# Layer-normed WKV time mixing, channel mixing and top-2 routed expert feed-forward

A Trainium2 kernel in raw Bass, and a series of changes to it. Each change is traced through the code, then its result is given.

The first part runs 8 chunks of 512 tokens through `pipeline`, which staggers each engine's steps by lags and puts the middle turns in a `Fori`; it ends with top-2 routing that scatters rows into one DRAM region per expert. VectorE then builds a table of 72 slots of 128 rows, and `rounds` takes these as 36 pairs through 6 rotating buffers: SP loads rows, TensorE and ScalarE compute, VectorE weighs, and GpSimd scatters results to `res_d`. The result of a token's lower-numbered expert goes to the first `TOKENS` rows and that of the higher-numbered one to the second. SP loads both halves back into `o_all`, and VectorE and GpSimd add them to `x_all`, the lower half first. Every ordering between engines is an explicit semaphore count, by 1 for compute and by 16 for a DMA.

## The inputs

The reference program's inputs, by name, type and shape:

~~~text
L0_attn_x: float32 [16, 256, 128]
L0_attn_ln1_g: float32 [128]
L0_attn_ln1_b: float32 [128]
L0_attn_Wk: float32 [128, 128]
L0_attn_Wv: float32 [128, 128]
L0_attn_Wr: float32 [128, 128]
L0_attn_Wo: float32 [128, 128]
L0_attn_time_decay: float32 [128]
L0_attn_time_first: float32 [128]
L0_attn_mix_k: float32 [128]
L0_attn_mix_v: float32 [128]
L0_attn_mix_r: float32 [128]
L0_attn_ln2_g: float32 [128]
L0_attn_ln2_b: float32 [128]
L0_attn_Wfk: float32 [128, 512]
L0_attn_Wfv: float32 [512, 128]
L0_attn_Wfr: float32 [128, 128]
L0_ffn_w12: float32 [8, 512, 128]
L0_ffn_w3: float32 [8, 128, 256]
L0_ffn_gate_w: float32 [8, 128]
~~~

## The kernel

This version passes the check below. Parts that the changes do not touch are left out, as marked.

~~~python
import concourse.bass as bass
from concourse import mybir
from concourse.alu_op_type import AluOpType as ALU
from contextlib import ExitStack
F32 = mybir.dt.float32
BF16 = mybir.dt.bfloat16
I32 = mybir.dt.int32
U32 = mybir.dt.uint32
ACT = mybir.ActivationFunctionType
B, L, D = 16, 256, 128
P = 128
TOKENS = B * L
TILES = TOKENS // P
TPC = 4
CT = TPC * P
BPC = CT // L
CHUNKS = TILES // TPC
FFN = 4 * D
FB = FFN // P
E, H = 8, 256
LN_EPS = 1e-5
WKV_EPS = 1e-8
VEC = {n: i for i, n in enumerate(
    ["ln1_g", "ln1_b", "mix_k", "mix_v", "mix_r", "ln2_g", "ln2_b", "time_decay", "time_first"])}
WOFF = {}
# ... lines 26 to 29 left out
WCOLS = _at
TOPK = 2
ROW = D + 2
REGION = TOKENS + P
EW = 2 * H + 2 * D
SLOTS = TOKENS * TOPK // P + E
IDLE = E
RESULTS = TOKENS * TOPK
PAIRS = SLOTS // 2
BUFS = 6
NOWHERE = 2 * RESULTS
def build(nc, x_in, w_in, v_in, experts_in, out):
    ctx = ExitStack()
    with ctx:
        def sb(name, shape, dt=F32):
            return ctx.enter_context(nc.sbuf_tensor(name, shape, dt))
        def bank(name):
            return ctx.enter_context(nc.psum_tensor(name, [P, CT], F32))
        def sem(name):
            return ctx.enter_context(nc.semaphore(name))
# ... lines 50 to 69 left out
        rden = sb("rden", [P, CT]); gated = sb("gated", [P, CT]); rw = sb("rw", [P, CT])
        x2 = sb("x2", [P, TPC, D]); z2 = sb("z2", [P, TPC, D])
        yn = sb("yn", [P, BPC, L + 1]); ysum = sb("ysum", [P, BPC, L])
        trr = sb("trr", [P, CT]); hr = sb("hr", [P, FB, CT]); kk = sb("kk", [P, FB, CT])
        ffn = sb("ffn", [P, CT]); x3 = sb("x3", [P, TPC, D]); xm = sb("xm", [P, TPC, D]); xmT = sb("xmT", [P, CT])
        rows_of = [sb(f"rows{n}", [P, TPC, TOPK, ROW]) for n in range(2)]
        pad = sb("pad", [P, ROW])
        tri = sb("tri", [P, P], BF16); ones = sb("ones", [P, P], BF16)
        rev = sb("rev", [P, TPC, E]); region = sb("region", [P, TPC, E]); token_no = sb("token_no", [P, TILES])
        sc = sb("sc", [P, TPC, E]); eq = sb("eq", [P, TPC, E]); low = sb("low", [P, TOPK, TPC]); higher = sb("higher", [P, TOPK, TPC])
        best = sb("best", [P, TOPK, TPC]); hot = sb("hot", [P, TOPK, TPC, E]); both = sb("both", [P, TPC, E], BF16)
        gap = sb("gap", [P, TPC]); egap = sb("egap", [P, TPC]); esum = sb("esum", [P, TPC]); prob = sb("prob", [P, TPC, TOPK])
        seen = sb("seen", [P, E], BF16); chunk_seen = sb("chunk_seen", [P, E], BF16)
        spot = sb("spot", [P, TPC, E]); spots = sb("spots", [P, TOPK, TPC, E]); pos_of = [sb(f"pos{n}", [P, TOPK, TPC], U32) for n in range(2)]
        total = sb("total", [P, E]); total_i = sb("total_i", [P, E], I32)
        ntile_i = sb("ntile_i", [P, E], I32); ntile = sb("ntile", [P, E]); cum = sb("cum", [P, E])
        ones_e = sb("ones_e", [P, E]); slot_no = sb("slot_no", [P, SLOTS])
        past = sb("past", [P, SLOTS, E]); past_tiles = sb("past_tiles", [P, SLOTS, E])
        slot_e = sb("slot_e", [P, SLOTS]); slot_first = sb("slot_first", [P, SLOTS])
        slot_row = sb("slot_row", [P, SLOTS], I32); slot_w = sb("slot_w", [P, SLOTS], I32)
        pair_slot = sb("pair_slot", [P, BUFS, PAIRS // BUFS]); used = sb("used", [P, TOPK, BUFS, PAIRS // BUFS])
        rounds_used = sb("rounds_used", [P, TOPK, BUFS]); last_scatter = sb("last_scatter", [P, TOPK, BUFS], I32)
        w_exp = sb("w_exp", [P, E * EW])
# ... lines 93 to 100 left out
        rows_d = nc.dram_tensor("rows_d", [E * REGION + IDLE * P, ROW], F32, kind="Internal").ap()
        res_d = nc.dram_tensor("res_d", [RESULTS, D], F32, kind="Internal").ap()
        p_up = [ctx.enter_context(nc.psum_tensor(f"p_up{n}", [P, 2, CT], F32)) for n in range(2)]
        p_h = [p_up[0][:, 0, :], p_up[0][:, 1, :]]; p_k = p_up[1][:, 0, :]; p_v = p_up[1][:, 1, :]
        p_tr = bank("p_tr"); p_r = bank("p_r"); p_tok = bank("p_tok"); p_f = bank("p_f")
        names = """x_first x_second x_rest weights_in vecs_in zeroed ident_ready halves ew_ready ew2_ready decay_ready
        ln1_stats ln1_moments ln1_var ln1_rstd z1_ready nm1_ready nm2_ready y1_ready z1_T xn_ready
        r_done k_done v_done exp_done gate_r gate_r1 ekv_ready num_ready den_ready den_eps rden_ready gated_ready rw_ready
        wo_done x2_ready res_ready ln2_stats ln2_moments ln2_var ln2_rstd z2_ready z2_T yn_ready ysum_ready
        rr_done trr_ready fk_done relu_done kk_ready fv_done ffn_ready x3_ready mix_rest_ready w_mixed
        ln3_stats x3_kept ln3_moments ln3_var ln3_rstd xm_ready xm_T xmT_ready scores_done stored
        pads consts scores_in picking both_ready gap_ready egap_ready
        esum_ready prob1 prob2 chunk_seen_ready seen_ready rank_done spot_ready spots_ready pos_ready rows_copied labelled order_known
        dispatched idle_filled pad_filled total_done total_int table_steps table_w table_row table_used z1_wait_taken y1_wait_taken experts_in
        xg_T xgT_ready up_done tanh_ready gate_h_ready hid_ready down_done
        yo_ready""".split() + [f"o_in{k}_{c}" for k in range(TOPK) for c in range(CHUNKS)]\
            + ["lower_added", "lower_added_pool", "higher_added"]
        names += [f"{n}{b}" for n in ("xg_loaded", "scattered") for b in range(BUFS)]
        S = {n: sem(n) for n in names}
        def W(n):
            a, b = WOFF[n]
            return w_sb[:, a:b]
        def V(n):
            return vec[:, VEC[n]:VEC[n] + 1]
        def is_last(c):
            return isinstance(c, int) and c == CHUNKS - 1
        def after_dispatched(eng, c):
            if not is_last(c):
                after(eng, "dispatched", 16 * TPC * TOPK * c)
        def after(eng, name, count):
            if isinstance(count, int) and count <= 0:
                return
            eng.wait_ge(S[name], count)
        def upto(count):
            return min(count, CHUNKS) if isinstance(count, int) else count
        LN1_GROUPS = [(0, 1), (1, 2), (2, 5), (5, CHUNKS)]
        def after_ln1(eng, c):
            group = [n for n, (first, last) in enumerate(LN1_GROUPS) if not isinstance(c, int) or first <= c < last][-1]
            eng.wait_ge(S["nm1_ready"], group + 1)
        def tiles(c):
            return slice(c * TPC, (c + 1) * TPC)
        def tiles_of(c):
            return bass.ds(c * TPC, TPC)
        block = ctx.enter_context(nc.Block())
        def pipeline(eng, steps):
            lags = [lag for _, lag in steps]
            first, last = min(lags), CHUNKS - 1 + max(lags)
            lo, hi = max(lags) + 1, CHUNKS - 1 + min(lags)
            def turn(i):
                for step, lag in steps:
                    if not isinstance(i, int) or 0 <= i - lag < CHUNKS:
                        step(i - lag)
            for i in range(first, lo):
                turn(i)
            with eng.Fori(lo, hi + 1) as i:
                turn(i)
            for i in range(hi + 1, last + 1):
                turn(i)
        def rounds(eng, steps, first_round):
            lags = [lag for _, lag in steps]
            last_round = (PAIRS - 1 + min(lags) - (BUFS - 1)) // BUFS
            def turn(r, u):
                for step, lag in steps:
                    if not isinstance(r, int) or 0 <= r * BUFS + u - lag < PAIRS:
                        off, place = divmod(u - lag, BUFS)
                        step(r * BUFS + (u - lag), r + off, place)
            for i in range(min(lags), first_round * BUFS):
                turn(i // BUFS, i % BUFS)
            with eng.Fori(first_round, last_round + 1) as r:
                for u in range(BUFS):
                    turn(r, u)
            for i in range((last_round + 1) * BUFS, PAIRS + max(lags)):
                turn(i // BUFS, i % BUFS)
        def fill_pads(eng, experts):
            for e in experts:
                n = eng.value_load(total_i[0:1, e:e + 1], min_val=0, max_val=TOKENS)
                eng.dma_start(rows_d[bass.ds(n + e * REGION, P), :], pad[:, :]).then_inc(S["pad_filled"], 16)
        DVE_CHUNKS = 5
        def add_result(eng, k, c, done):
            eng.wait_ge(S[f"o_in{k}_{c}"], 16)
            eng.tensor_tensor(x_all[:, tiles(c), :], x_all[:, tiles(c), :], o_all[:, k, tiles(c), :], ALU.add).then_inc(S[done], 1)
        @block.sync
        def _(sp):
            sp.dma_start(x_all[:, 0:TPC, :], x_in[:, 0:TPC, :]).then_inc(S["x_first"], 16)
            sp.dma_start(x_all[:, TPC:2 * TPC, :], x_in[:, TPC:2 * TPC, :]).then_inc(S["x_second"], 16)
            sp.dma_start(x_all[:, 2 * TPC:, :], x_in[:, 2 * TPC:, :]).then_inc(S["x_rest"], 16)
            def keep(c):
                after(sp, "x3_ready", c + 1)
                sp.dma_start(x_all[:, tiles_of(c), :], x3[:, :, :]).then_inc(S["x3_kept"], 16)
            pipeline(sp, [(keep, 0)])
            sp.wait_ge(S["total_int"], 1)
            sp.wait_ge(S["pads"], 3)
            fill_pads(sp, range(0, E, 2))
            def first_rows(q):
                return [nc.values_load(slot_row[0:1, bass.ds(q * 2 + n, 1)], engines=(mybir.EngineType.SP,),
                                       min_val=0, max_val=E * REGION + (IDLE - 1) * P) for n in range(2)]
            sp.wait_ge(S["table_row"], 1)
            early = [first_rows(q) for q in range(2)]
            sp.wait_ge(S["pad_filled"], 16 * E)
            sp.wait_ge(S["idle_filled"], 16)
            sp.wait_ge(S["dispatched"], 16 * TILES * TOPK)
            def load(q, r, u):
                first_row = early[q] if isinstance(q, int) and q < len(early) else first_rows(q)
                after(sp, "yo_ready", q - BUFS + 1)
                for n in range(2):
                    sp.dma_start(xg[u][:, n, :], rows_d[bass.ds(first_row[n], P), :]).then_inc(S[f"xg_loaded{u}"], 16)
            rounds(sp, [(load, 0)], 1)
            sp.wait_ge(S["table_used"], 1)
            for k in range(TOPK):
                written = [nc.values_load(last_scatter[0:1, k, u:u + 1], engines=(mybir.EngineType.SP,), min_val=32,
                                          max_val=32 * PAIRS // BUFS) for u in range(BUFS)]
                for u in range(BUFS):
                    sp.wait_ge(S[f"scattered{u}"], written[u])
                res_v = res_d[k * TOKENS:(k + 1) * TOKENS, :].rearrange("(p t) d -> p t d", p=P)
                for c in range(CHUNKS):
                    sp.dma_start(o_all[:, k, tiles(c), :], res_v[:, tiles(c), :]).then_inc(S[f"o_in{k}_{c}"], 16)
        @block.gpsimd
        def _(pool):
# ... lines 219 to 224 left out
            pool.affine_select(out=ident[:, :], in_=ident[:, :], compare_op=ALU.not_equal, fill=1.0, base=0,
                               pattern=[[-1, P]], channel_multiplier=1).then_inc(S["ident_ready"], 1)
            pool.memset(ones[:, :], 1.0).then_inc(S["consts"], 1)
            pool.memset(tri[:, :], 1.0).then_inc(S["consts"], 1)
            pool.memset(pad[:, :], 0.0).then_inc(S["pads"], 1)
            pool.wait_ge(S["pads"], 1)
            pool.memset(pad[:, D:D + 1].bitcast(I32), NOWHERE).then_inc(S["pads"], 1)
            pool.memset(ones_e[:, :], 1.0).then_inc(S["consts"], 1)
            pool.wait_ge(S["consts"], 2)
            pool.affine_select(out=tri[:, :], in_=tri[:, :], compare_op=ALU.is_gt, fill=0.0, base=0,
                               pattern=[[1, P]], channel_multiplier=-1).then_inc(S["consts"], 1)
            small = dict(channel_multiplier=0, allow_small_or_imprecise_dtypes=True)
            pool.iota(rev[:, :, :], pattern=[[0, TPC], [-1, E]], base=E, **small).then_inc(S["consts"], 1)
            pool.iota(region[:, :, :], pattern=[[0, TPC], [REGION, E]], base=0, **small).then_inc(S["consts"], 1)
            pool.iota(slot_no[:, :], pattern=[[1, SLOTS]], base=0, **small).then_inc(S["consts"], 1)
            pool.iota(pair_slot[:, :, :], pattern=[[2, BUFS], [2 * BUFS, PAIRS // BUFS]], base=0, **small).then_inc(S["consts"], 1)
            pool.iota(token_no[:, :], pattern=[[1, TILES]], base=0, channel_multiplier=TILES,
                      allow_small_or_imprecise_dtypes=True).then_inc(S["consts"], 1)
            pool.wait_ge(S["pads"], 2)
            pool.memset(pad[:, D + 1:D + 2], 0.0).then_inc(S["pads"], 1)
            pool.wait_ge(S["halves"], 1)
            def ln1_power(n):
                first, last = LN1_GROUPS[n]
                part = slice(first * TPC, last * TPC)
                pool.wait_ge(S["ln1_var"], last)
                pool.tensor_tensor(rs1[:, :, part], var1[:, :, part], neg_half[:, :, part], ALU.pow).then_inc(S["ln1_rstd"], 1)
                pool.wait_ge(S["ln1_rstd"], n + 1)
                pool.tensor_tensor(nm1[:, :, part], rs1[:, :, part],
                                   neg1[:, part].rearrange("p (o t) -> p o t", o=1).to_broadcast([P, 2, (last - first) * TPC]),
                                   ALU.mult).then_inc(S["nm1_ready"], 1)
            for n in range(len(LN1_GROUPS) - 1):
                ln1_power(n)
            def last_ln1_power(c):
                if isinstance(c, int) and c == 0:
                    ln1_power(len(LN1_GROUPS) - 1)
            def ln2_power(c):
                after(pool, "ln2_var", c + 1)
                after(pool, "z2_ready", c)
                pool.tensor_tensor(rs2[:, :], var2[:, :], neg_half[:, 0, 0:TPC], ALU.pow).then_inc(S["ln2_rstd"], 1)
                after(pool, "ln2_rstd", c + 1)
                pool.tensor_tensor(nm2[:, :], rs2[:, :], neg2[:, :], ALU.mult).then_inc(S["nm2_ready"], 1)
            def add_residual(c):
                after(pool, "x2_ready", c + 1)
                pool.tensor_tensor(x_all[:, tiles_of(c), :], x_all[:, tiles_of(c), :], x2[:, :, :], ALU.add)\
                    .then_inc(S["res_ready"], 1)
            def gate_sums(c):
                after(pool, "gate_r1", c + 1)
                after(pool, "num_ready", c + 1)
                after(pool, "rw_ready", c)
                pool.tensor_tensor(gated[:, :], tr[:, :], num[:, :], ALU.mult).then_inc(S["gated_ready"], 1)
            def add_ffn(c):
                after(pool, "ffn_ready", c + 1)
                after(pool, "res_ready", c + 1)
                after(pool, "x3_kept", 16 * c)
                after(pool, "xm_ready", c)
                pool.tensor_tensor(x3[:, :, :], ffn[:, :].rearrange("p (t d) -> p t d", t=TPC),
                                   x_all[:, tiles_of(c), :], ALU.add).then_inc(S["x3_ready"], 1)
            def shift_sum(c):
                after(pool, "yn_ready", c + 1)
                after(pool, "fk_done", FB * c)
                pool.tensor_tensor(ysum[:, :, :], yn[:, :, 1:L + 1], yn[:, :, 0:L], ALU.add)\
                    .then_inc(S["ysum_ready"], 1)
            def ln3_power(c):
                after(pool, "ln3_var", c + 1)
                after(pool, "xm_ready", c)
                pool.tensor_tensor(rs3[:, :], var3[:, :], neg_half[:, 0, 0:TPC], ALU.pow).then_inc(S["ln3_rstd"], 1)
            def dispatch(c, tiles):
                if 0 in tiles:
                    after(pool, "rows_copied", c + 1)
                    after(pool, "labelled", c + 1)
                    after(pool, "prob2", c + 1)
                    after(pool, "pos_ready", c + 1)
                for t in tiles:
                    for k in range(TOPK):
                        row = pos_of[is_last(c)][:, k, t:t + 1]
                        pool.indirect_dma_start(
                            out=rows_d[:, :], out_offset=bass.IndirectOffsetOnAxis(ap=row, axis=0),
                            in_=rows_of[is_last(c)][:, t, k, :], in_offset=None, bounds_check=c + E * REGION, oob_is_err=False)\
                            .then_inc(S["dispatched"], 16)
            def dispatch_first(c):
                dispatch(c, [0, 1])
            def dispatch_second(c):
                dispatch(c, [2, 3])
            pipeline(pool, [(add_ffn, 3), (shift_sum, 2), (add_residual, 2), (ln3_power, 3), (last_ln1_power, 2),
                            (dispatch_first, 4), (ln2_power, 1), (dispatch_second, 4), (gate_sums, 0)])
            def scatter(q, r, u):
                after(pool, "yo_ready", q + 1)
                for n in range(2):
                    row = result_row[u][:, n:n + 1]
                    pool.indirect_dma_start(
                        out=res_d[:, :], out_offset=bass.IndirectOffsetOnAxis(ap=row, axis=0),
                        in_=yo[u][:, n, :], in_offset=None, bounds_check=q + RESULTS, oob_is_err=False)\
                        .then_inc(S[f"scattered{u}"], 16)
            rounds(pool, [(scatter, 0)], 0)
            pool.wait_ge(S["x3_kept"], 16 * CHUNKS)
            for c in range(DVE_CHUNKS, CHUNKS):
                add_result(pool, 0, c, "lower_added_pool")
            for u in range(BUFS):
                pool.wait_ge(S[f"scattered{u}"], 32 * PAIRS // BUFS)
        @block.scalar
        def _(act):
            act.dma_start(vec[:, :], v_in).then_inc(S["vecs_in"], 16)
            act.dma_start(w_sb[:, :], w_in).then_inc(S["weights_in"], 16)
            act.dma_start(w_exp[:, :], experts_in).then_inc(S["experts_in"], 16)
            act.wait_ge(S["pads"], 3)
            act.dma_start(rows_d[E * REGION:, :].rearrange("(k p) w -> p k w", p=P),
                          pad[:, :].rearrange("p (o w) -> p o w", o=1).to_broadcast([P, IDLE, ROW])).then_inc(S["idle_filled"], 16)
            act.wait_ge(S["vecs_in"], 16)
            act.activation(ew[:, 0:1], V("time_decay"), ACT.Exp).then_inc(S["ew_ready"], 1)
            act.wait_ge(S["ew_ready"], 1)
            act.activation(ew[:, 1:2], ew[:, 0:1], ACT.Exp, scale=-1.0).then_inc(S["ew2_ready"], 1)
            act.wait_ge(S["zeroed"], 2)
            act.wait_ge(S["ew2_ready"], 1)
            dv = decay[:, :].rearrange("p (b l) -> p b l", b=BPC)
            act.activation(dv[:, :, 1:L], dv[:, :, 1:L], ACT.Identity, bias=ew[:, 1:2]).then_inc(S["decay_ready"], 1)
            mix = vec[:, VEC["mix_k"]:VEC["mix_k"] + 3]
            act.activation(rest_mix[:, :], mix, ACT.Copy, scale=-1.0, bias=1.0).then_inc(S["mix_rest_ready"], 1)
            act.wait_ge(S["mix_rest_ready"], 1)
            act.wait_ge(S["weights_in"], 16)
            for n, w in enumerate(["Wk", "Wv", "Wr"]):
                act.activation(w_mix[:, n, 0, :], W(w), ACT.Copy, scale=mix[:, n:n + 1])
                act.activation(w_mix[:, n, 1, :], W(w), ACT.Copy, scale=rest_mix[:, n:n + 1]).then_inc(S["w_mixed"], 1)
            act.activation(wfv_half[:, :], W("Wfv"), ACT.Copy, scale=0.5).then_inc(S["w_mixed"], 1)
            def normed_x(c):
                after(act, "z1_T", c + 1)
                after(act, "r_done", c)
                act.activation(xn[:, :, 1:L + 1], p_tr[:, :].rearrange("p (b l) -> p b l", b=BPC), ACT.Identity,
                               bias=V("ln1_b"), scale=V("ln1_g")).then_inc(S["xn_ready"], 1)
            def first_apply(c):
                after_ln1(act, c)
                after(act, "z1_T", c)
                after(act, "z1_wait_taken", c)
                act.activation(z1_wait[:, :], V("mix_k"), ACT.Copy).then_inc(S["z1_wait_taken"], 1)
                for t in range(TPC):
                    xt = x_all[:, bass.ds(c * TPC + t, 1), :].rearrange("p o d -> p (o d)")
                    last = act.activation(z1[:, t, :], xt, ACT.Identity, scale=rs1[:, 1, bass.ds(c * TPC + t, 1)],
                                          bias=nm1[:, 1, bass.ds(c * TPC + t, 1)])
                last.then_inc(S["z1_ready"], 1)
            def first_norm(c):
                after_ln1(act, c)
                after(act, "x2_ready", c)
                after(act, "y1_wait_taken", c)
                act.activation(y1_wait[:, :], V("mix_k"), ACT.Copy).then_inc(S["y1_wait_taken"], 1)
                for t in range(TPC):
                    xt = x_all[:, bass.ds(c * TPC + t, 1), :].rearrange("p o d -> p (o d)")
                    last = act.activation(y1[:, t, :], xt, ACT.Identity, scale=rs1[:, 0, bass.ds(c * TPC + t, 1)],
                                          bias=nm1[:, 0, bass.ds(c * TPC + t, 1)])
                last.then_inc(S["y1_ready"], 1)
            def second_apply(c):
                after(act, "nm2_ready", c + 1)
                after(act, "z2_T", c)
                for t in range(TPC):
                    last = act.activation(z2[:, t, :], x2[:, t, :], ACT.Identity, scale=rs2[:, t:t + 1], bias=nm2[:, t:t + 1])
                last.then_inc(S["z2_ready"], 1)
            def exps(c):
                after(act, "k_done", c + 1)
                after(act, "den_ready", c)
                pk = p_k[:, :].rearrange("p (b l) -> p b l", b=BPC)
                act.activation(ek[:, :, 0:1], pk[:, :, 0:1], ACT.Exp, bias=V("time_first"))
                act.activation(ek[:, :, 1:L], pk[:, :, 1:L], ACT.Exp).then_inc(S["exp_done"], 1)
            def tanh_r(c):
                after(act, "r_done", c + 1)
                after(act, "gated_ready", c)
                act.activation(tr[:, :], p_r[:, :], ACT.Tanh, scale=0.5).then_inc(S["gate_r"], 1)
                after(act, "gate_r", c + 1)
                act.activation(tr[:, :], tr[:, :], ACT.Copy, bias=1.0).then_inc(S["gate_r1"], 1)
            def normed_y(c):
                after(act, "z2_T", c + 1)
                after(act, "ysum_ready", c)
                after(act, "rr_done", c)
                act.activation(yn[:, :, 1:L + 1], p_tr[:, :].rearrange("p (b l) -> p b l", b=BPC), ACT.Identity,
                               bias=V("ln2_b"), scale=V("ln2_g")).then_inc(S["yn_ready"], 1)
            def gate_y(c):
                after(act, "rr_done", c + 1)
                after(act, "ffn_ready", c)
                act.activation(trr[:, :], p_tok[:, :], ACT.Tanh, scale=0.5).then_inc(S["trr_ready"], 1)
            def relu(f):
                def step(c):
                    after(act, "fv_done", FB * (c - 1) + f + 1)
                    after(act, "fk_done", FB * c + f + 1)
                    act.activation(hr[:, f, :], p_h[f % 2][:, :], ACT.Relu, scale=0.5).then_inc(S["relu_done"], 1)
                return step
            def square(f):
                def step(c):
                    after(act, "relu_done", FB * c + f + 1)
                    act.activation(kk[:, f, :], hr[:, f, :], ACT.Square).then_inc(S["kk_ready"], 1)
                return step
            def normed_m(c):
                after(act, "xm_T", c + 1)
                after(act, "scores_done", c)
                act.activation(xmT[:, :], p_tr[:, :], ACT.Copy).then_inc(S["xmT_ready"], 1)
            def copy_rows(c):
                after(act, "xm_ready", c + 1)
                after_dispatched(act, c)
                twice = xm[:, :, :].rearrange("p t (o d) -> p t o d", o=1).to_broadcast([P, TPC, TOPK, D])
                act.activation(rows_of[is_last(c)][:, :, :, 0:D], twice, ACT.Copy).then_inc(S["rows_copied"], 1)
            def gap_exp(c):
                after(act, "gap_ready", c + 1)
                after(act, "prob2", c)
                act.activation(egap[:, :], gap[:, :], ACT.Exp).then_inc(S["egap_ready"], 1)
# ... lines 425 to 433 left out
            def tanh(q, _, u):
                after(act, "up_done", q + 1)
                after(act, "gate_h_ready", q)
                act.activation(th[:, :, :], p_up[u % 2][:, :, 0:H], ACT.Tanh, scale=0.5).then_inc(S["tanh_ready"], 1)
            def turned_rows(q, _, u):
                after(act, "xg_T", q + 1)
                after(act, "up_done", q - 1)
                act.activation(xgT[u % 2][:, :, :], p_tr[:, 0:2 * P].rearrange("p (n m) -> p n m", n=2), ACT.Copy)\
                    .then_inc(S["xgT_ready"], 1)
            def expert_weights(q, _, u):
                act.load(loaded, slot_w[0:1, bass.ds(q * 2, 2)])
                for n in range(2):
                    first_col = act.snap(loaded[n], min_val=0, max_val=(E - 1) * EW)
                    act.activation(w_up[u % 2][:, n, :], w_exp[:, bass.ds(first_col, 2 * H)], ACT.Copy)
# ... lines 448 to 457 left out
            def warm_up(products, unread):
                for _ in range(products):
                    pe.matmul(unread[:, :], ident[:, :], W("Wfk"), start=True, stop=True)
            warm_up(1, p_f)
            pe.wait_ge(S["w_mixed"], 4)
            def turn_tiles(src, done):
                for t in range(TPC):
                    mm = pe.transpose(p_tr[:, t * P:(t + 1) * P], src[:, t, :], ident[:, :])
                mm.then_inc(S[done], 1)
            def turn_x(c):
                after(pe, "z1_ready", c + 1)
                after(pe, "xmT_ready", c - 3)
                if isinstance(c, int):
                    after(pe, "yn_ready", c - 2)
                    after(pe, "xn_ready", c)
                turn_tiles(z1, "z1_T")
            def project(n, p_out, done, guards):
                def step(c):
                    after(pe, "xn_ready", c + 1)
                    for name, count in guards(c):
                        after(pe, name, count)
                    o = p_out[:, :].rearrange("p (b l) -> p b l", b=BPC)
                    pe.matmul(o, w_mix[:, n, 0, :], xn[:, :, 1:L + 1], start=True, stop=False)
                    pe.matmul(o, w_mix[:, n, 1, :], xn[:, :, 0:L], start=False, stop=True).then_inc(S[done], 1)
                return step
# ... lines 483 to 485 left out
            def attn_out(c):
                after(pe, "rw_ready", c + 1)
                after(pe, "trr_ready", c)
                for t in range(TPC):
                    mm = pe.matmul(p_tok[:, t * P:(t + 1) * P], rw[:, t * P:(t + 1) * P], W("Wo"),
                                   start=True, stop=True)
                mm.then_inc(S["wo_done"], 1)
            def turn_y(c):
                after(pe, "z2_ready", c + 1)
                after(pe, "xn_ready", upto(c + 3))
                if isinstance(c, int):
                    after(pe, "xmT_ready", c - 1)
                turn_tiles(z2, "z2_T")
            def gate_in(c):
                after(pe, "yn_ready", c + 1)
                after(pe, "x2_ready", c + 1)
                for t in range(TPC):
                    tile = yn[:, t // 2, 1 + (t % 2) * P:1 + (t % 2 + 1) * P]
                    mm = pe.matmul(p_tok[:, t * P:(t + 1) * P], tile, W("Wfr"), start=True, stop=True)
                mm.then_inc(S["rr_done"], 1)
            def ffn_in(f):
                def step(c):
                    after(pe, "ysum_ready", c + 1)
                    after(pe, "relu_done", FB * c + f - 1)
                    pe.matmul(p_h[f % 2][:, :], W("Wfk")[:, f * P:(f + 1) * P],
                              ysum[:, :, :].rearrange("p b l -> p (b l)"), start=True, stop=True)\
                        .then_inc(S["fk_done"], 1)
                return step
# ... lines 514 to 563 left out
            def turn_rows(q, r, u):
                after(pe, f"xg_loaded{u}", r * 32 + 32)
                after(pe, "xgT_ready", q)
                for n in range(2):
                    mm = pe.transpose(p_tr[:, n * P:(n + 1) * P], xg[u][:, n, 0:D], ident[:, :])
                mm.then_inc(S["xg_T"], 1)
            def up(q, _, u):
                after(pe, "xgT_ready", q + 1)
                for n in range(2):
                    for h in range(2 * H // P):
                        mm = pe.matmul(p_up[u % 2][:, n, h * P:(h + 1) * P], w_up[u % 2][:, n, h * P:(h + 1) * P],
                                       xgT[u % 2][:, n, :], start=True, stop=True)
                mm.then_inc(S["up_done"], 1)
# ... lines 577 to 589 left out
        def _(dve):
# ... lines 591 to 612 left out
            def ln1_group(n):
                first, last = LN1_GROUPS[n]
                if last - first == 1:
                    ln1(first)
                else:
                    with dve.Fori(first, last) as c:
                        ln1(c)
            for n in range(len(LN1_GROUPS) - 1):
                ln1_group(n)
            def last_ln1(c):
                if isinstance(c, int) and c == 0:
                    ln1_group(len(LN1_GROUPS) - 1)
# ... lines 625 to 637 left out
            def invert(c):
                after(dve, "den_eps", c + 1)
                dve.reciprocal(rden[:, :], den[:, :]).then_inc(S["rden_ready"], 1)
            def receptance(c):
                after(dve, "gated_ready", c + 1)
                after(dve, "rden_ready", c + 1)
                after(dve, "wo_done", c)
                dve.tensor_tensor(rw[:, :], gated[:, :], rden[:, :], ALU.mult).then_inc(S["rw_ready"], 1)
# ... lines 646 to 657 left out
            def gated_ffn(c):
                after(dve, "fv_done", FB * (c + 1))
                after(dve, "trr_ready", c + 1)
                after(dve, "x3_ready", c)
                dve.scalar_tensor_tensor(out=ffn[:, :], in0=trr[:, :], scalar=1.0, in1=p_f[:, :],
                                         op0=ALU.add, op1=ALU.mult).then_inc(S["ffn_ready"], 1)
            def ln3(c):
                after(dve, "x3_ready", c + 1)
                moments(lambda t: x3[:, t, :], st3, mv3, "ln3", c)
                after(dve, "ln3_rstd", c)
                dve.tensor_scalar(var3[:, :], mv3[:, :, 1], LN_EPS, None, ALU.add).then_inc(S["ln3_var"], 1)
# ... lines 669 to 676 left out
            def flat(ap, o):
                return ap.rearrange("p (t o) -> p t o", o=1).to_broadcast([P, TPC, E])
            PICKS = 10
            def picked(c, ins, n):
                ins.then_inc(S["picking"], 1)
                after(dve, "picking", c * PICKS + n)
            def pick_one(c, k, n, sc):
                picked(c, dve.tensor_reduce(best[:, k, :], sc, mybir.AxisListType.X, ALU.max), n + 1)
                picked(c, dve.tensor_tensor(eq[:, :, :], sc, flat(best[:, k, :], E), ALU.is_equal), n + 2)
                picked(c, dve.tensor_tensor(eq[:, :, :], eq[:, :, :], rev[:, :, :], ALU.mult), n + 3)
                picked(c, dve.tensor_reduce(low[:, k, :], eq[:, :, :], mybir.AxisListType.X, ALU.max), n + 4)
                picked(c, dve.tensor_tensor(hot[:, k, :, :], rev[:, :, :], flat(low[:, k, :], E), ALU.is_equal), n + 5)
# ... lines 689 to 699 left out
            def place(c):
# ... lines 701 to 707 left out
                for k in range(TOPK):
                    last = dve.tensor_tensor(spots[:, k, :, :], hot[:, k, :, :], spot[:, :, :], ALU.mult)
                last.then_inc(S["spots_ready"], 1)
                after(dve, "chunk_seen_ready", c + 1)
                dve.tensor_tensor(seen[:, :], seen[:, :], chunk_seen[:, :], ALU.add).then_inc(S["seen_ready"], 1)
                after(dve, "spots_ready", c + 1)
                after_dispatched(dve, c)
                with nc.allow_low_precision(reason="whole numbers under 2**24, summed in float32"):
                    dve.tensor_reduce(pos_of[is_last(c)][:, :, :], spots[:, :, :, :], mybir.AxisListType.X, ALU.add)\
                        .then_inc(S["pos_ready"], 1)
            def label(c):
                after(dve, "egap_ready", c + 1)
                dve.tensor_scalar(esum[:, :], egap[:, :], 1.0, None, ALU.add).then_inc(S["esum_ready"], 1)
                dve.tensor_tensor(higher[:, 0, :], low[:, 0, :], low[:, 1, :], ALU.is_lt)
                dve.tensor_tensor(higher[:, 1, :], low[:, 1, :], low[:, 0, :], ALU.is_lt).then_inc(S["order_known"], 1)
                after(dve, "order_known", c + 1)
                after_dispatched(dve, c)
                rows = rows_of[is_last(c)]
                for k in range(TOPK):
                    last = dve.scalar_tensor_tensor(out=rows[:, :, k, D].bitcast(I32), in0=higher[:, k, :],
                                                    scalar=float(TOKENS), in1=token_no[:, tiles_of(c)],
                                                    op0=ALU.mult, op1=ALU.add)
                last.then_inc(S["labelled"], 1)
                after(dve, "esum_ready", c + 1)
                dve.reciprocal(prob[:, :, 0], esum[:, :]).then_inc(S["prob1"], 1)
                after(dve, "prob1", c + 1)
                dve.tensor_copy(rows[:, :, 0, D + 1], prob[:, :, 0])
                dve.tensor_tensor(rows[:, :, 1, D + 1], prob[:, :, 0], egap[:, :], ALU.mult).then_inc(S["prob2"], 1)
            pipeline(dve, [(place, 4), (ln3, 3), (last_ln1, 2), (label, 4), (wkv_sums, 0), (ln3_apply, 3), (ln2, 1),
                           (invert, 0), (pick, 3), (gated_ffn, 2), (receptance, 0)])
            steps_made = [0]
            def link(ins):
                steps_made[0] += 1
                ins.then_inc(S["table_steps"], 1)
                dve.wait_ge(S["table_steps"], steps_made[0])
            dve.wait_ge(S["total_done"], 1)
            link(dve.tensor_copy(total[:, :], p_r[:, 0:E]))
            dve.tensor_copy(total_i[:, :], total[:, :]).then_inc(S["total_int"], 1)
            link(dve.tensor_scalar(ntile_i[:, :], total[:, :], float(P - 1), None, ALU.add))
            link(dve.tensor_scalar(ntile_i[:, :], ntile_i[:, :], P.bit_length() - 1, None, ALU.arith_shift_right))
            link(dve.tensor_copy(ntile[:, :], ntile_i[:, :]))
            link(dve.tensor_tensor_scan(cum[:, :], ones_e[:, :], ntile[:, :], 0.0, ALU.mult, ALU.add))
            over_e = lambda ap: ap.rearrange("p (s o) -> p s o", o=1).to_broadcast([P, SLOTS, E])
            over_s = lambda ap: ap.rearrange("p (o e) -> p o e", o=1).to_broadcast([P, SLOTS, E])
            link(dve.tensor_tensor(past[:, :, :], over_e(slot_no[:, :]), over_s(cum[:, :]), ALU.is_ge))
            link(dve.tensor_reduce(slot_e[:, :], past[:, :, :], mybir.AxisListType.X, ALU.add))
            dve.tensor_scalar(slot_w[:, :], slot_e[:, :], float(E - 1), float(EW), ALU.min, ALU.mult).then_inc(S["table_w"], 1)
            link(dve.tensor_tensor(past_tiles[:, :, :], past[:, :, :], over_s(ntile[:, :]), ALU.mult))
            link(dve.tensor_reduce(slot_first[:, :], past_tiles[:, :, :], mybir.AxisListType.X, ALU.add))
            link(dve.tensor_tensor(slot_first[:, :], slot_no[:, :], slot_first[:, :], ALU.subtract))
            link(dve.tensor_scalar(slot_first[:, :], slot_first[:, :], float(P), None, ALU.mult))
            dve.scalar_tensor_tensor(out=slot_row[:, :], in0=slot_e[:, :], scalar=float(REGION), in1=slot_first[:, :],
                                     op0=ALU.mult, op1=ALU.add).then_inc(S["table_row"], 1)
            for k in range(TOPK):
                tiles_until = cum[:, E - TOPK + k:E - TOPK + k + 1]
                last = dve.tensor_scalar(used[:, k, :, :], pair_slot[:, :, :], tiles_until, None, ALU.is_lt)
            link(last)
            link(dve.tensor_reduce(rounds_used[:, :, :], used[:, :, :, :], mybir.AxisListType.X, ALU.add))
            dve.tensor_scalar(last_scatter[:, :, :], rounds_used[:, :, :], 1.0, 32.0, ALU.max, ALU.mult).then_inc(S["table_used"], 1)
            def gate_hidden(q, _, u):
                after(dve, "tanh_ready", q + 1)
                after(dve, "hid_ready", q)
                dve.scalar_tensor_tensor(out=gate_h[:, :, :], in0=th[:, :, :], scalar=1.0, in1=p_up[u % 2][:, :, 0:H],
                                         op0=ALU.add, op1=ALU.mult).then_inc(S["gate_h_ready"], 1)
                after(dve, "gate_h_ready", q + 1)
                after(dve, "down_done", q - 1)
                dve.tensor_tensor(hid[u % 2][:, :, :, :].rearrange("p n j m -> p n (j m)"), gate_h[:, :, :],
                                  p_up[u % 2][:, :, H:2 * H], ALU.mult).then_inc(S["hid_ready"], 1)
            def weigh(q, r, u):
                after(dve, "down_done", q + 1)
                after(dve, f"scattered{u}", r * 32)
                dve.tensor_copy(result_row[u][:, :].rearrange("p (n o) -> p n o", o=1),
                                xg[u][:, :, D:D + 1].bitcast(U32))
                for n in range(2):
                    last = dve.tensor_scalar(yo[u][:, n, :], (p_r, p_f)[u % 2][:, n * D:(n + 1) * D], xg[u][:, n, D + 1:D + 2], 0.5,
                                             ALU.mult, ALU.mult)
                last.then_inc(S["yo_ready"], 1)
            rounds(dve, [(gate_hidden, 0), (weigh, 1)], 2)
            dve.wait_ge(S["x3_kept"], 16 * CHUNKS)
            for c in range(DVE_CHUNKS):
                add_result(dve, 0, c, "lower_added")
            for c in range(CHUNKS):
                if c < DVE_CHUNKS:
                    dve.wait_ge(S["lower_added"], c + 1)
                else:
                    dve.wait_ge(S["lower_added_pool"], c - DVE_CHUNKS + 1)
                add_result(dve, 1, c, "higher_added")
def kernel(**inputs):
    import numpy as np
    import concourse.bacc as bacc
# ... lines 798 to 811 left out
    args = [nc.dram_tensor(k, v.shape, F32, kind="ExternalInput").ap() for k, v in arrays.items()]
    args.append(nc.dram_tensor("out", [P, TILES, D], F32, kind="ExternalOutput").ap())
# ... lines 814 to 817 left out
~~~

## The check

Each version is built for the chip and then run in the instruction-level simulator with its race detector on. The run must end, and the outputs must be finite and agree with the reference within bounds. A version can fail by a data race (a PSUM bank conflict among them), a semaphore race, a deadlock, NaN or inf, wrong values, a read of memory that it has not written, or a refusal by the build. The simulator fills memory that was never written with NaN and refuses most reads of bytes that still belong to an earlier tile.

## Change 1, to the kernel above

This one passes the check and is taken as given; a later change starts from it.

~~~diff
--- before.py
+++ after.py
@@ -237,7 +237,8 @@
             pool.iota(rev[:, :, :], pattern=[[0, TPC], [-1, E]], base=E, **small).then_inc(S["consts"], 1)
             pool.iota(region[:, :, :], pattern=[[0, TPC], [REGION, E]], base=0, **small).then_inc(S["consts"], 1)
             pool.iota(slot_no[:, :], pattern=[[1, SLOTS]], base=0, **small).then_inc(S["consts"], 1)
-            pool.iota(pair_slot[:, :, :], pattern=[[2, BUFS], [2 * BUFS, PAIRS // BUFS]], base=0, **small).then_inc(S["consts"], 1)
+            pool.iota(pair_slot[:, :, :], pattern=[[2, BUFS], [2 * BUFS, PAIRS // BUFS]], base=0, **small)\
+                .then_inc(S["consts"], 1)
             pool.iota(token_no[:, :], pattern=[[1, TILES]], base=0, channel_multiplier=TILES,
                       allow_small_or_imprecise_dtypes=True).then_inc(S["consts"], 1)
             pool.wait_ge(S["pads"], 2)
~~~

## Change 2, on top of change 1

This one passes the check and is taken as given; later changes start from it.

~~~diff
--- before.py
+++ after.py
@@ -76,11 +76,14 @@
         pad = sb("pad", [P, ROW])
         tri = sb("tri", [P, P], BF16); ones = sb("ones", [P, P], BF16)
         rev = sb("rev", [P, TPC, E]); region = sb("region", [P, TPC, E]); token_no = sb("token_no", [P, TILES])
-        sc = sb("sc", [P, TPC, E]); eq = sb("eq", [P, TPC, E]); low = sb("low", [P, TOPK, TPC]); higher = sb("higher", [P, TOPK, TPC])
+        sc = sb("sc", [P, TPC, E]); eq = sb("eq", [P, TPC, E])
+        low = sb("low", [P, TOPK, TPC]); higher = sb("higher", [P, TOPK, TPC])
         best = sb("best", [P, TOPK, TPC]); hot = sb("hot", [P, TOPK, TPC, E]); both = sb("both", [P, TPC, E], BF16)
-        gap = sb("gap", [P, TPC]); egap = sb("egap", [P, TPC]); esum = sb("esum", [P, TPC]); prob = sb("prob", [P, TPC, TOPK])
+        gap = sb("gap", [P, TPC]); egap = sb("egap", [P, TPC])
+        esum = sb("esum", [P, TPC]); prob = sb("prob", [P, TPC, TOPK])
         seen = sb("seen", [P, E], BF16); chunk_seen = sb("chunk_seen", [P, E], BF16)
-        spot = sb("spot", [P, TPC, E]); spots = sb("spots", [P, TOPK, TPC, E]); pos_of = [sb(f"pos{n}", [P, TOPK, TPC], U32) for n in range(2)]
+        spot = sb("spot", [P, TPC, E]); spots = sb("spots", [P, TOPK, TPC, E])
+        pos_of = [sb(f"pos{n}", [P, TOPK, TPC], U32) for n in range(2)]
         total = sb("total", [P, E]); total_i = sb("total_i", [P, E], I32)
         ntile_i = sb("ntile_i", [P, E], I32); ntile = sb("ntile", [P, E]); cum = sb("cum", [P, E])
         ones_e = sb("ones_e", [P, E]); slot_no = sb("slot_no", [P, SLOTS])
@@ -110,8 +113,10 @@
         rr_done trr_ready fk_done relu_done kk_ready fv_done ffn_ready x3_ready mix_rest_ready w_mixed
         ln3_stats x3_kept ln3_moments ln3_var ln3_rstd xm_ready xm_T xmT_ready scores_done stored
         pads consts scores_in picking both_ready gap_ready egap_ready
-        esum_ready prob1 prob2 chunk_seen_ready seen_ready rank_done spot_ready spots_ready pos_ready rows_copied labelled order_known
-        dispatched idle_filled pad_filled total_done total_int table_steps table_w table_row table_used z1_wait_taken y1_wait_taken experts_in
+        esum_ready prob1 prob2 chunk_seen_ready seen_ready rank_done spot_ready spots_ready pos_ready rows_copied
+        labelled order_known
+        dispatched idle_filled pad_filled total_done total_int table_steps table_w table_row table_used
+        z1_wait_taken y1_wait_taken experts_in
         xg_T xgT_ready up_done tanh_ready gate_h_ready hid_ready down_done
         yo_ready""".split() + [f"o_in{k}_{c}" for k in range(TOPK) for c in range(CHUNKS)]\
             + ["lower_added", "lower_added_pool", "higher_added"]
@@ -178,7 +183,8 @@
         DVE_CHUNKS = 5
         def add_result(eng, k, c, done):
             eng.wait_ge(S[f"o_in{k}_{c}"], 16)
-            eng.tensor_tensor(x_all[:, tiles(c), :], x_all[:, tiles(c), :], o_all[:, k, tiles(c), :], ALU.add).then_inc(S[done], 1)
+            eng.tensor_tensor(x_all[:, tiles(c), :], x_all[:, tiles(c), :], o_all[:, k, tiles(c), :],
+                              ALU.add).then_inc(S[done], 1)
         @block.sync
         def _(sp):
             sp.dma_start(x_all[:, 0:TPC, :], x_in[:, 0:TPC, :]).then_inc(S["x_first"], 16)
@@ -375,7 +381,8 @@
                 after(act, "nm2_ready", c + 1)
                 after(act, "z2_T", c)
                 for t in range(TPC):
-                    last = act.activation(z2[:, t, :], x2[:, t, :], ACT.Identity, scale=rs2[:, t:t + 1], bias=nm2[:, t:t + 1])
+                    last = act.activation(z2[:, t, :], x2[:, t, :], ACT.Identity, scale=rs2[:, t:t + 1],
+                                          bias=nm2[:, t:t + 1])
                 last.then_inc(S["z2_ready"], 1)
             def exps(c):
                 after(act, "k_done", c + 1)
@@ -752,7 +759,8 @@
             over_s = lambda ap: ap.rearrange("p (o e) -> p o e", o=1).to_broadcast([P, SLOTS, E])
             link(dve.tensor_tensor(past[:, :, :], over_e(slot_no[:, :]), over_s(cum[:, :]), ALU.is_ge))
             link(dve.tensor_reduce(slot_e[:, :], past[:, :, :], mybir.AxisListType.X, ALU.add))
-            dve.tensor_scalar(slot_w[:, :], slot_e[:, :], float(E - 1), float(EW), ALU.min, ALU.mult).then_inc(S["table_w"], 1)
+            dve.tensor_scalar(slot_w[:, :], slot_e[:, :], float(E - 1), float(EW), ALU.min, ALU.mult)\
+                .then_inc(S["table_w"], 1)
             link(dve.tensor_tensor(past_tiles[:, :, :], past[:, :, :], over_s(ntile[:, :]), ALU.mult))
             link(dve.tensor_reduce(slot_first[:, :], past_tiles[:, :, :], mybir.AxisListType.X, ALU.add))
             link(dve.tensor_tensor(slot_first[:, :], slot_no[:, :], slot_first[:, :], ALU.subtract))
@@ -764,7 +772,8 @@
                 last = dve.tensor_scalar(used[:, k, :, :], pair_slot[:, :, :], tiles_until, None, ALU.is_lt)
             link(last)
             link(dve.tensor_reduce(rounds_used[:, :, :], used[:, :, :, :], mybir.AxisListType.X, ALU.add))
-            dve.tensor_scalar(last_scatter[:, :, :], rounds_used[:, :, :], 1.0, 32.0, ALU.max, ALU.mult).then_inc(S["table_used"], 1)
+            dve.tensor_scalar(last_scatter[:, :, :], rounds_used[:, :, :], 1.0, 32.0, ALU.max, ALU.mult)\
+                .then_inc(S["table_used"], 1)
             def gate_hidden(q, _, u):
                 after(dve, "tanh_ready", q + 1)
                 after(dve, "hid_ready", q)
@@ -780,8 +789,8 @@
                 dve.tensor_copy(result_row[u][:, :].rearrange("p (n o) -> p n o", o=1),
                                 xg[u][:, :, D:D + 1].bitcast(U32))
                 for n in range(2):
-                    last = dve.tensor_scalar(yo[u][:, n, :], (p_r, p_f)[u % 2][:, n * D:(n + 1) * D], xg[u][:, n, D + 1:D + 2], 0.5,
-                                             ALU.mult, ALU.mult)
+                    last = dve.tensor_scalar(yo[u][:, n, :], (p_r, p_f)[u % 2][:, n * D:(n + 1) * D],
+                                             xg[u][:, n, D + 1:D + 2], 0.5, ALU.mult, ALU.mult)
                 last.then_inc(S["yo_ready"], 1)
             rounds(dve, [(gate_hidden, 0), (weigh, 1)], 2)
             dve.wait_ge(S["x3_kept"], 16 * CHUNKS)
~~~

## Change 3, on top of change 2

~~~diff
--- before.py
+++ after.py
@@ -161,9 +161,9 @@
                 turn(i)
             for i in range(hi + 1, last + 1):
                 turn(i)
-        def rounds(eng, steps, first_round):
+        def rounds(eng, steps, first_round, peeled_rounds=0):
             lags = [lag for _, lag in steps]
-            last_round = (PAIRS - 1 + min(lags) - (BUFS - 1)) // BUFS
+            last_round = (PAIRS - 1 + min(lags) - (BUFS - 1)) // BUFS - peeled_rounds
             def turn(r, u):
                 for step, lag in steps:
                     if not isinstance(r, int) or 0 <= r * BUFS + u - lag < PAIRS:
@@ -180,7 +180,10 @@
             for e in experts:
                 n = eng.value_load(total_i[0:1, e:e + 1], min_val=0, max_val=TOKENS)
                 eng.dma_start(rows_d[bass.ds(n + e * REGION, P), :], pad[:, :]).then_inc(S["pad_filled"], 16)
-        DVE_CHUNKS = 5
+        DVE_CHUNKS = 3
+        def is_last_pair(q):
+            assert (RESULTS - (E - 1)) // P + E - 1 <= SLOTS - 2
+            return isinstance(q, int) and q == PAIRS - 1
         def add_result(eng, k, c, done):
             eng.wait_ge(S[f"o_in{k}_{c}"], 16)
             eng.tensor_tensor(x_all[:, tiles(c), :], x_all[:, tiles(c), :], o_all[:, k, tiles(c), :],
@@ -314,7 +317,13 @@
                 dispatch(c, [2, 3])
             pipeline(pool, [(add_ffn, 3), (shift_sum, 2), (add_residual, 2), (ln3_power, 3), (last_ln1_power, 2),
                             (dispatch_first, 4), (ln2_power, 1), (dispatch_second, 4), (gate_sums, 0)])
+            def add_lower():
+                pool.wait_ge(S["x3_kept"], 16 * CHUNKS)
+                for c in range(DVE_CHUNKS, CHUNKS):
+                    add_result(pool, 0, c, "lower_added_pool")
             def scatter(q, r, u):
+                if is_last_pair(q):
+                    add_lower()
                 after(pool, "yo_ready", q + 1)
                 for n in range(2):
                     row = result_row[u][:, n:n + 1]
@@ -322,10 +331,7 @@
                         out=res_d[:, :], out_offset=bass.IndirectOffsetOnAxis(ap=row, axis=0),
                         in_=yo[u][:, n, :], in_offset=None, bounds_check=q + RESULTS, oob_is_err=False)\
                         .then_inc(S[f"scattered{u}"], 16)
-            rounds(pool, [(scatter, 0)], 0)
-            pool.wait_ge(S["x3_kept"], 16 * CHUNKS)
-            for c in range(DVE_CHUNKS, CHUNKS):
-                add_result(pool, 0, c, "lower_added_pool")
+            rounds(pool, [(scatter, 0)], 0, peeled_rounds=1)
             for u in range(BUFS):
                 pool.wait_ge(S[f"scattered{u}"], 32 * PAIRS // BUFS)
         @block.scalar
@@ -783,7 +789,13 @@
                 after(dve, "down_done", q - 1)
                 dve.tensor_tensor(hid[u % 2][:, :, :, :].rearrange("p n j m -> p n (j m)"), gate_h[:, :, :],
                                   p_up[u % 2][:, :, H:2 * H], ALU.mult).then_inc(S["hid_ready"], 1)
+            def add_lower():
+                dve.wait_ge(S["x3_kept"], 16 * CHUNKS)
+                for c in range(DVE_CHUNKS):
+                    add_result(dve, 0, c, "lower_added")
             def weigh(q, r, u):
+                if is_last_pair(q):
+                    add_lower()
                 after(dve, "down_done", q + 1)
                 after(dve, f"scattered{u}", r * 32)
                 dve.tensor_copy(result_row[u][:, :].rearrange("p (n o) -> p n o", o=1),
@@ -793,9 +805,6 @@
                                              xg[u][:, n, D + 1:D + 2], 0.5, ALU.mult, ALU.mult)
                 last.then_inc(S["yo_ready"], 1)
             rounds(dve, [(gate_hidden, 0), (weigh, 1)], 2)
-            dve.wait_ge(S["x3_kept"], 16 * CHUNKS)
-            for c in range(DVE_CHUNKS):
-                add_result(dve, 0, c, "lower_added")
             for c in range(CHUNKS):
                 if c < DVE_CHUNKS:
                     dve.wait_ge(S["lower_added"], c + 1)
~~~

The change runs the lower additions before the last pair's `scatter` and `weigh`, peels one GpSimd round through `peeled_rounds`, and sets `DVE_CHUNKS` to 3. Two things are to be checked: whether every `o_in0_*` load can complete without the last pair's scatter, and whether `is_last_pair` is true exactly once on each engine, so that `lower_added` and `lower_added_pool` reach their awaited counts.

SP issues the `o_in0_*` loads after `sp.wait_ge(S[f"scattered{u}"], written[u])`. For `k` = 0, `written[u]` counts 32 per pair whose `pair_slot` is below column 6 of `cum`, the tiles of experts 0 to 6; the floor of 1 concerns round 0 only. `label` sends a token's lower expert, at most 6, to rows below `TOKENS`. Seven experts fill at most (8192 - 7) // 128 + 7 = 70 tiles, and pair 35 starts at slot 70, so it is not counted. The waits need pairs 0 to 34 only, whose `weigh` and `scatter` precede `add_lower` on their engines.

On GpSimd `last_round` is 30 // 6 - 1 = 4, so the tail passes the integers 30 to 35, and 35 occurs once. On VectorE `last_round` is 5; the single tail turn, 36, calls `weigh` at lag 1 with 35, while the head stops at 10. GpSimd therefore raises `lower_added_pool` 5 times and VectorE raises `lower_added` 3 times. The closing loop asks for exactly 5 and 3.

Verdict: it passes the check.

Result: the version passed the check.

## Change 4, on top of change 2

~~~diff
--- before.py
+++ after.py
@@ -181,6 +181,9 @@
                 n = eng.value_load(total_i[0:1, e:e + 1], min_val=0, max_val=TOKENS)
                 eng.dma_start(rows_d[bass.ds(n + e * REGION, P), :], pad[:, :]).then_inc(S["pad_filled"], 16)
         DVE_CHUNKS = 5
+        def is_last_pair(q):
+            assert (RESULTS - (E - 1)) // P + E - 1 <= SLOTS - 2
+            return isinstance(q, int) and q == PAIRS - 1
         def add_result(eng, k, c, done):
             eng.wait_ge(S[f"o_in{k}_{c}"], 16)
             eng.tensor_tensor(x_all[:, tiles(c), :], x_all[:, tiles(c), :], o_all[:, k, tiles(c), :],
@@ -314,7 +317,13 @@
                 dispatch(c, [2, 3])
             pipeline(pool, [(add_ffn, 3), (shift_sum, 2), (add_residual, 2), (ln3_power, 3), (last_ln1_power, 2),
                             (dispatch_first, 4), (ln2_power, 1), (dispatch_second, 4), (gate_sums, 0)])
+            def add_lower():
+                pool.wait_ge(S["x3_kept"], 16 * CHUNKS)
+                for c in range(DVE_CHUNKS, CHUNKS):
+                    add_result(pool, 0, c, "lower_added_pool")
             def scatter(q, r, u):
+                if is_last_pair(q):
+                    add_lower()
                 after(pool, "yo_ready", q + 1)
                 for n in range(2):
                     row = result_row[u][:, n:n + 1]
@@ -323,9 +332,6 @@
                         in_=yo[u][:, n, :], in_offset=None, bounds_check=q + RESULTS, oob_is_err=False)\
                         .then_inc(S[f"scattered{u}"], 16)
             rounds(pool, [(scatter, 0)], 0)
-            pool.wait_ge(S["x3_kept"], 16 * CHUNKS)
-            for c in range(DVE_CHUNKS, CHUNKS):
-                add_result(pool, 0, c, "lower_added_pool")
             for u in range(BUFS):
                 pool.wait_ge(S[f"scattered{u}"], 32 * PAIRS // BUFS)
         @block.scalar
@@ -783,7 +789,13 @@
                 after(dve, "down_done", q - 1)
                 dve.tensor_tensor(hid[u % 2][:, :, :, :].rearrange("p n j m -> p n (j m)"), gate_h[:, :, :],
                                   p_up[u % 2][:, :, H:2 * H], ALU.mult).then_inc(S["hid_ready"], 1)
+            def add_lower():
+                dve.wait_ge(S["x3_kept"], 16 * CHUNKS)
+                for c in range(DVE_CHUNKS):
+                    add_result(dve, 0, c, "lower_added")
             def weigh(q, r, u):
+                if is_last_pair(q):
+                    add_lower()
                 after(dve, "down_done", q + 1)
                 after(dve, f"scattered{u}", r * 32)
                 dve.tensor_copy(result_row[u][:, :].rearrange("p (n o) -> p n o", o=1),
@@ -793,9 +805,6 @@
                                              xg[u][:, n, D + 1:D + 2], 0.5, ALU.mult, ALU.mult)
                 last.then_inc(S["yo_ready"], 1)
             rounds(dve, [(gate_hidden, 0), (weigh, 1)], 2)
-            dve.wait_ge(S["x3_kept"], 16 * CHUNKS)
-            for c in range(DVE_CHUNKS):
-                add_result(dve, 0, c, "lower_added")
             for c in range(CHUNKS):
                 if c < DVE_CHUNKS:
                     dve.wait_ge(S["lower_added"], c + 1)
~~~

The change moves the lower additions into `add_lower`, called from `scatter` and `weigh` when `is_last_pair(q)` is true, leaving `rounds` and `DVE_CHUNKS` as they are. Two things are to be checked: whether `q` reaches both functions as the Python integer `PAIRS - 1` exactly once, and whether every `o_in0_*` load can complete without the last pair's scatter.

`rounds` gives each step `r * BUFS + (u - lag)`, which is a Python integer only outside the `Fori`. On VectorE the lags are 0 and 1, `last_round` is 30 // 6 = 5, and the tail has one turn, 36, where `weigh` receives 35; `add_lower` is traced there once. On GpSimd `rounds(pool, [(scatter, 0)], 0)` puts rounds 0 to 5, all 36 pairs, in the `Fori`, and the tail runs from 36 to 36, which is empty. There `q` rests on a register, `isinstance(q, int)` is false, and GpSimd's `add_lower` is never traced.

Experts 0 to 6 fill at most 63 + 7 = 70 tiles and pair 35 starts at slot 70, so the `o_in0_*` loads do not need its scatter. VectorE's own additions raise `lower_added` to 5.

The closing loop passes `c` = 0 to 4. At `c` = 5 it waits for `lower_added_pool` to reach 1. The only additions that raise it stand in the untraced `add_lower`, so the count stays 0 and VectorE never finishes.

Verdict: it deadlocks.

Result: the version deadlocked.

~~~text
DeadlockException: Deadlock detected!
simulate(): machine quiescent with 5 timeline(s) still parked — deadlock:
  The program has branches, so an instruction said to be still to come may never run.
  Core 0: DVE is stuck at I-5000 (EventSemaphore, just before kernel.py:189): lower_added_pool (Sem221) is 0 and must be >= 1. Nothing found on this core adds to it.
  Core 0: PL is stuck at I-5022 (EventSemaphore): barrier_Pool_Activation_PE_DVE_SP_gather (Sem96) is 2 and must be >= 4. ACT I-5013 (Drain, just after kernel.py:465) would add 1, but comes 4 instructions after I-2339, where ACT is stuck; 1 more instruction would add to it.
[cut]
~~~

## Change 5, on top of change 2

~~~diff
--- before.py
+++ after.py
@@ -180,7 +180,10 @@
             for e in experts:
                 n = eng.value_load(total_i[0:1, e:e + 1], min_val=0, max_val=TOKENS)
                 eng.dma_start(rows_d[bass.ds(n + e * REGION, P), :], pad[:, :]).then_inc(S["pad_filled"], 16)
-        DVE_CHUNKS = 5
+        DVE_CHUNKS = 3
+        def is_last_pair(q):
+            assert (RESULTS - (E - 1)) // P + E - 1 <= SLOTS - 2
+            return isinstance(q, int) and q == PAIRS - 1
         def add_result(eng, k, c, done):
             eng.wait_ge(S[f"o_in{k}_{c}"], 16)
             eng.tensor_tensor(x_all[:, tiles(c), :], x_all[:, tiles(c), :], o_all[:, k, tiles(c), :],
@@ -314,7 +317,13 @@
                 dispatch(c, [2, 3])
             pipeline(pool, [(add_ffn, 3), (shift_sum, 2), (add_residual, 2), (ln3_power, 3), (last_ln1_power, 2),
                             (dispatch_first, 4), (ln2_power, 1), (dispatch_second, 4), (gate_sums, 0)])
+            def add_lower():
+                pool.wait_ge(S["x3_kept"], 16 * CHUNKS)
+                for c in range(DVE_CHUNKS, CHUNKS):
+                    add_result(pool, 0, c, "lower_added_pool")
             def scatter(q, r, u):
+                if is_last_pair(q):
+                    add_lower()
                 after(pool, "yo_ready", q + 1)
                 for n in range(2):
                     row = result_row[u][:, n:n + 1]
@@ -323,9 +332,6 @@
                         in_=yo[u][:, n, :], in_offset=None, bounds_check=q + RESULTS, oob_is_err=False)\
                         .then_inc(S[f"scattered{u}"], 16)
             rounds(pool, [(scatter, 0)], 0)
-            pool.wait_ge(S["x3_kept"], 16 * CHUNKS)
-            for c in range(DVE_CHUNKS, CHUNKS):
-                add_result(pool, 0, c, "lower_added_pool")
             for u in range(BUFS):
                 pool.wait_ge(S[f"scattered{u}"], 32 * PAIRS // BUFS)
         @block.scalar
@@ -783,7 +789,13 @@
                 after(dve, "down_done", q - 1)
                 dve.tensor_tensor(hid[u % 2][:, :, :, :].rearrange("p n j m -> p n (j m)"), gate_h[:, :, :],
                                   p_up[u % 2][:, :, H:2 * H], ALU.mult).then_inc(S["hid_ready"], 1)
+            def add_lower():
+                dve.wait_ge(S["x3_kept"], 16 * CHUNKS)
+                for c in range(DVE_CHUNKS):
+                    add_result(dve, 0, c, "lower_added")
             def weigh(q, r, u):
+                if is_last_pair(q):
+                    add_lower()
                 after(dve, "down_done", q + 1)
                 after(dve, f"scattered{u}", r * 32)
                 dve.tensor_copy(result_row[u][:, :].rearrange("p (n o) -> p n o", o=1),
@@ -793,9 +805,6 @@
                                              xg[u][:, n, D + 1:D + 2], 0.5, ALU.mult, ALU.mult)
                 last.then_inc(S["yo_ready"], 1)
             rounds(dve, [(gate_hidden, 0), (weigh, 1)], 2)
-            dve.wait_ge(S["x3_kept"], 16 * CHUNKS)
-            for c in range(DVE_CHUNKS):
-                add_result(dve, 0, c, "lower_added")
             for c in range(CHUNKS):
                 if c < DVE_CHUNKS:
                     dve.wait_ge(S["lower_added"], c + 1)
~~~

The change calls the lower additions from `scatter` and `weigh` through `add_lower` at the last pair, sets `DVE_CHUNKS` to 3, and leaves `rounds` as it is. Two things are to be checked: whether the `o_in0_*` loads depend only on scatters issued before `add_lower`, and whether both engines trace `add_lower` once, so that `lower_added_pool` reaches `CHUNKS - DVE_CHUNKS`.

For `k` = 0, `last_scatter` holds, per buffer, 32 for each pair whose first slot lies below column 6 of `cum`, and at least 32 for round 0. Experts 0 to 6 fill at most (8192 - 7) // 128 + 7 = 70 tiles, and pair 35 begins at slot 70, so the `o_in0_*` loads wait for scatters of pairs 0 to 34 only. VectorE reaches `add_lower` after weighing those pairs, and its three additions can run.

`is_last_pair` needs a Python integer. VectorE's `rounds` has lag 1 for `weigh`, so its tail turn 36 passes the integer 35, and `lower_added` reaches 3. GpSimd's `rounds` has lag 0 and `last_round` = 30 // 6 = 5. Its `Fori` covers rounds 0 to 5, 36 pairs in all, and the tail from 36 to 36 holds no turn. Every `q` that `scatter` sees is built on the loop register, so no lower addition for chunks 3 to 7 is emitted on GpSimd.

The closing VectorE loop passes `c` = 0, 1 and 2. At `c` = 3, `dve.wait_ge(S["lower_added_pool"], c - DVE_CHUNKS + 1)` asks for 1 of a semaphore that receives 0 increments instead of 5. VectorE stays there.

Verdict: it deadlocks.

Result: the version deadlocked.

~~~text
DeadlockException: Deadlock detected!
simulate(): machine quiescent with 5 timeline(s) still parked — deadlock:
  The program has branches, so an instruction said to be still to come may never run.
  Core 0: DVE is stuck at I-4990 (EventSemaphore, just before kernel.py:189): lower_added_pool (Sem221) is 0 and must be >= 1. Nothing found on this core adds to it.
  Core 0: SP is stuck at I-5016 (EventSemaphore, just after kernel.py:225): barrier_Pool_Activation_PE_DVE_SP_release (Sem97) is 0 and must be >= 1. PL I-5019 (EventSemaphore) would add 4, but comes 1 instruction after I-5018, where PL is stuck.
[cut]
~~~
